# A change to a kernel

A Trainium2 kernel in raw Bass. Each change is traced through the code before it is run; then its result is given, and at the end why.

## The inputs

From the reference program:

~~~python
kernel_name = 'mk_flamingo_gated_d1_seqx_r4_d8d570'
~~~

The reference program's inputs, by name, type and shape:

~~~text
x: float32 [32, 256, 256]
ctx_1024: float32 [32, 77, 256]
mask_BxS2_if0: int32 [32, 77]
g_xattn: float32 [1]
g_ffn: float32 [1]
L0_xattn_W: float32 [256, 256]
L0_xattn_b: float32 [256]
L0_ffn_w_in: float32 [1024, 256]
L0_ffn_w_out: float32 [256, 512]
L0_ffn_w1: float32 [1024, 256]
L0_ffn_w2: float32 [8, 256, 512]
L0_ffn_wg: float32 [2, 256]
L0_ffn_we: float32 [8, 256]
L0_ffn_gb: float32 [2]
L0_ffn_eb: float32 [8]
~~~

## The kernel

This version passes the check below. Parts that the changes do not touch are left out, as marked.

~~~python
from contextlib import ExitStack
import concourse.bass as bass
from concourse import mybir
F = mybir.dt.float32
R = mybir.dt.float32r
BF = mybir.dt.bfloat16
I32 = mybir.dt.int32
ALU = mybir.AluOpType
ACT = mybir.ActivationFunctionType
AX = mybir.AxisListType.X
P = 128
NB, S, D, K = 32, 256, 256, 77
H, DH = 16, 16
G = 2
KR = 100
HID = 512
NE = 8
EPS = 1e-5
NEG = -1e30
# ... lines 20 to 25 stand in the diff
        self.count = {}
        self.lists = {e: [] for e in ("pe", "act", "dve", "pool", "sp")}
    def op(self, eng, fn, *waits, mark=True):
        ev = None
        if mark:
            self.count[eng] = self.count.get(eng, 0) + 1
            ev = (eng, self.count[eng])
        self.lists[eng].append((waits, fn, eng if mark else None, 1))
        return ev
    def dma(self, eng, sem, fn, *waits):
        self.count[sem] = self.count.get(sem, 0) + 16
        self.lists[eng].append((waits, fn, sem, 16))
        return (sem, self.count[sem])
    def emit(self, eng, e):
        seen = {}
        for waits, fn, sem, inc in self.lists[eng]:
# ... lines 42 to 49 left out
            if sem is not None:
# ... lines 51 to 54 left out
class Banks:
    def __init__(self, tensors):
        self.t = tensors
        self.free = [[] for _ in tensors]
        self.n = 0
    def take(self):
        i = self.n % len(self.t)
        self.n += 1
        waits = self.free[i]
        self.free[i] = []
        return self.t[i], i, waits
    def release(self, i, *evs):
        self.free[i] = list(evs)
def build(nc, A, out):
    ctx = ExitStack()
# ... lines 70 to 79 stand in the diff
        banks = [ctx.enter_context(nc.psum_tensor(f"bank{i}", [P, 512], F)) for i in range(8)]
        PA = Banks(banks[0:5])
        PF = Banks(banks[5:8])
        def sbs(c):
            def sb(name, shape, dt=F):
                return c.enter_context(nc.sbuf_tensor(name, shape, dt))
# ... lines 86 to 95 stand in the diff
        caus = sb("caus", [P, K])
        cauT = sb("cauT", [K, K], BF)
        mhalf = sb("mhalf", [P, 2])
        mkT = sb("mkT", [K, NB], I32)
        pbias = sb("pbias", [K, NB])
        brow = sb("brow", [P, D])
        lbias = sb("lbias", [10, 1])
        winh = sb("winh", [P, 2, 1024], R)
        winl = sb("winl", [P, 2, 1024], R)
        woh = sb("woh", [P, 4, D], R)
        wol = sb("wol", [P, 4, D], R)
        wth = sb("wth", [P, 2, D], R)
        wtl = sb("wtl", [P, 2, D], R)
        wgf = sb("wgf", [P, 2, 10])
# ... lines 110 to 124 stand in the diff
        mv = sb("mv", [P, 2, 2, 2])
# ... lines 126 to 144 stand in the diff
        x2l = sb("x2l", [P, 2, 2, 512], R)
        tt = sb("tt", [P, 512])
        gf = sb("gf", [P, 2, 512])
        gh = sb("gh", [P, 4, 512], R)
# ... lines 149 to 154 stand in the diff
            return pooled[0]
        c_id0 = pool(lambda e: e.memset(ident[:, :], 0.0))
        c_cz = pool(lambda e: e.memset(caus[:, :], 0.0))
        c_id = pool(lambda e: e.affine_select(out=ident[:, :], in_=ident[:, :], compare_op=ALU.not_equal,
                    fill=1.0, base=0, pattern=[[-1, P]], channel_multiplier=1), c_id0)
        c_ca = pool(lambda e: e.affine_select(out=caus[:, :], in_=caus[:, :], compare_op=ALU.is_ge,
                    fill=NEG, base=0, pattern=[[-1, K]], channel_multiplier=1), c_cz)
        c_idb = q.op("dve", lambda e: e.tensor_copy(identb[:, :], ident[:, :]), c_id)
        c_cat = pool(lambda e: e.memset(cauT[:, :], 0.0))
# ... lines 164 to 169 stand in the diff
        c_bd = pool(lambda e: e.affine_select(out=bd[:, :], in_=bd[:, :], compare_op=ALU.is_ge, fill=0.0,
                    base=15, pattern=[[16, 8]], channel_multiplier=-1), c_bd)
        c_ks0 = q.op("dve", lambda e: e.memset(Kst[0:96, :, :, :, :].bitcast(F), 0.0))
        c_ks1 = pool(lambda e: e.memset(Kst[96:KR, :, :, :, :].bitcast(F), 1.0))
        kp = Kst[96:KR, :, :, :, :].rearrange("r s g (p j) k -> r (s g p) j k", j=2)
        for j, rows in ((0, (1, 3)), (1, (0, 2))):
            for r in rows:
# ... lines 177 to 182 stand in the diff
        c_wg1 = q.op("dve", lambda e: e.memset(wgl[:, :, :].bitcast(F), 0.0))
        d_c = q.dma("sp", "cst", lambda e: e.dma_start(mkT[:, :], A["maskT"]))
        d_c = q.dma("sp", "cst", lambda e: e.dma_start(brow[:, :], A["L0_xattn_b"].partition_broadcast(P)))
        d_c = q.dma("sp", "cst", lambda e: e.dma_start(gx[:, 0:1], A["g_xattn"].partition_broadcast(P)))
        d_c = q.dma("sp", "cst", lambda e: e.dma_start(gx[:, 1:2], A["g_ffn"].partition_broadcast(P)))
        d_c = q.dma("sp", "cst", lambda e: e.dma_start(lbias[0:2, :], A["L0_ffn_gb"].rearrange("(n a) -> n a", a=1)))
# ... lines 189 to 194 stand in the diff
        d_w1 = q.dma("sp", "w1", lambda e: e.dma_start(
            stage[:, 2048:3072].rearrange("p (c n) -> p c n", c=4), A["woutT"].rearrange("(c p) n -> p c n", p=P)))
        d_w2 = q.dma("sp", "w2", lambda e: e.dma_start(
            stage[:, 3072:3584].rearrange("p (c n) -> p c n", c=2), A["WT"].rearrange("(c p) n -> p c n", p=P)))
        def split(src, hi, lo, *w):
            a = q.op("act", lambda e: e.activation(hi, src, ACT.Copy), *w)
            return q.op("dve", lambda e: e.tensor_tensor(lo, src, hi.bitcast(F), ALU.subtract), a, *w), a
        c_tg = q.op("act", lambda e: e.activation(tg[:, 0:2], gx[:, :], ACT.Tanh), d_c)
        c_tgh = q.op("dve", lambda e: e.tensor_scalar(tg[:, 2:3], tg[:, 1:2], 0.5, None, ALU.mult), c_tg)
        c_b = q.op("dve", lambda e: e.tensor_scalar(brow[:, :], brow[:, :], tg[:, 0:1], None, ALU.mult), c_tg, d_c)
        c_pb = q.op("dve", lambda e: e.tensor_scalar(pbias[:, :], mkT[:, :], 1.0, NEGP, ALU.is_equal, ALU.mult), d_c)
        w_g, _ = split(wgf[:, :, :], wgh[:, :, 0:10], wgl[:, :, 0:10], d_c, c_wg0, c_wg1)
        w_t, _ = split(stage[:, 3072:3584].rearrange("p (c n) -> p c n", c=2), wth[:, :, :], wtl[:, :, :], d_w2)
        w_in, _ = split(stage[:, 0:2048].rearrange("p (c n) -> p c n", c=2), winh[:, :, :], winl[:, :, :], d_w0)
        w_out, _ = split(stage[:, 2048:3072].rearrange("p (c n) -> p c n", c=4), woh[:, :, :], wol[:, :, :], d_w1)
        Pt_free = [w_out]
        E = {}
        def old(name, n, *k):
            return E[(name, n, *k)] if n >= 0 else None
# ... lines 214 to 279 left out
        def transposed(src, dh, dl, w, wdst):
            bk, i, free = PA.take()
            v = bk[:, :].rearrange("p (c t) -> p c t", c=2)
            for t in range(2):
                for c in range(2):
                    last = t == 1 and c == 1
# ... lines 286 to 292 left out
        def s1(b):
            s = b % 2
            src = xt[:, b % 2, :, :]
            n = norm(src, xn[:, :, :], 0, [E["x", b]], [old("xnT", b - 1)])
            E["xn", b] = n
            yield
            h, l, m = transposed(xn[:, :, :], xTh[:, s, :, :], xTl[:, s, :, :], [n],
                                 [old("xw", b - 2), old("mm", b - 2)])
            E["xnT", b] = m
            E["xTh", b] = h
            for k, t in ((0, xTh), (1, xTl)):
                d = q.dma("sp", f"xw{s}", lambda e, k=k, t=t: e.dma_start(
                    xd[s, k].rearrange("(c p) t -> p c t", p=P), t[:, s, :, :].bitcast(F)), h, l, old("xs", b - 2))
# ... lines 306 to 315 stand in the diff
        def s2(b):
            s, gi, g = b % 2, b // G, b % G
            ks = gi % 2
            for r, k in enumerate((0, 0, 1)):
                d = q.dma("sp", f"xs{s}", lambda e, r=r, k=k: e.dma_start(
                    Xs[32 * r:32 * r + 32, s, :, :].bitcast(F), xd[s, k].rearrange("(m r) t -> r m t", r=32)),
                    E["xw", b], old("sT", b - 2))
            E["xs", b] = d
            for t in range(2):
                for f in range(4):
                    bk, i, free = PA.take()
# ... lines 327 to 342 left out
            hi = q.op("dve", lambda e: e.tensor_copy(mcat[:, s, :, 0:2, :], v), n, old("mT", b - 2))
            lo = q.op("dve", lambda e: e.tensor_tensor(mcat[:, s, :, 2:4, :], v, mcat[:, s, :, 0:2, :].bitcast(F),
# ... lines 345 to 450 left out
        def ffn1(c):
# ... lines 452 to 454 left out
            for fc in range(4):
# ... lines 456 to 473 left out
                f_ = q.op("dve", lambda e, bb=bb, g2=g2: e.tensor_tensor(gf[:, g2, :], tt[:, :], bb[:, :], ALU.mult),
# ... lines 475 to 478 left out
                h_ = q.op("act", lambda e, fc=fc, g2=g2: e.activation(gh[:, fc, :], gf[:, g2, :], ACT.Copy), f_,
                          old("so", c - 1))
                l_ = pool(lambda e, fc=fc, g2=g2: e.tensor_tensor(
# ... lines 482 to 486 left out
            bk, i, free = PF.take()
            n = 0
            for cc in range(2):
# ... lines 490 to 494 left out
                if cc == 0:
                    yield
            E["lgm", c] = m
            a = q.op("act", lambda e, bk=bk: e.activation(lgT[:, :], bk[0:10, :], ACT.Identity, bias=lbias[:, 0:1]), m, d_c,
                     old("lgt", c - 1))
            PF.release(i, a)
            yield
            bk, i, free = PF.take()
            for t in range(4):
                m = q.op("pe", lambda e, t=t, bk=bk: e.transpose(
# ... lines 505 to 511 stand in the diff
            for hb in range(2):
                b = 2 * c + hb
                bk, i, free = PF.take()
                v = bk[:, :].rearrange("p (t n) -> p t n", t=2)
                for t in range(2):
                    o = hb * S + t * P
                    n = 0
                    for fc in range(4):
                        for x, w in ((gh, woh), (gh, wol), (gl, woh)):
                            m = q.op("pe", lambda e, t=t, fc=fc, x=x, w=w, n=n, o=o, v=v: e.matmul(
                                v[:, t, :], x[:, fc, o:o + P], w[:, fc, :], start=n == 0, stop=n == 11),
                                w_out, *parts[fc], *free, mark=t == 1 and n == 11)
                            n += 1
                        if fc == 1 or (fc == 3 and t == 0):
# ... lines 526 to 538 stand in the diff
            gens = [(f(i - n), at) for n, f, at in SLOTS if 0 <= i - n < NB]
            if i % 2 == 0 and i < NB:
                gens.append((kv(i // 2), (0, 2, 4, 6, 8)))
            for slot in range(10):
                for g_, at in gens:
                    if slot in at:
                        next(g_)
                while done[0] < PIECES * (10 * (i - 5) + slot - LATE) // 20:
                    next(behind, None)
                    done[0] += 1
            for g_, at in gens:
                assert next(g_, "end") == "end"
            if i % 2 == 1 and i < NB - 1:
                kv_load(i // 2 + 1)
# ... lines 553 to 563 stand in the diff
        for _ in shared:
            pass
        end1 = [(n, v) for n, v in q.count.items()]
        ph1.close()
        ph2 = ExitStack()
# ... lines 569 to 736 stand in the diff
        def _(e):
            q.emit("sp", e)
        @block.scalar
        def _(e):
            q.emit("act", e)
        @block.vector
        def _(e):
            q.emit("dve", e)
        @block.gpsimd
        def _(e):
            q.emit("pool", e)
        @block.tensor
        def _(e):
            q.emit("pe", e)
def kernel(**inputs):
# ... lines 752 to 754 left out
    from concourse.bass_utils import run_bass_kernel_spmd as _run
    a = {k: _np.asarray(v) for k, v in inputs.items()}
    arrays = {k: a[k] for k in ("x", "ctx_1024", "mask_BxS2_if0", "g_xattn", "g_ffn", "L0_xattn_b", "L0_ffn_gb",
                                "L0_ffn_eb")}
    arrays["maskT"] = a["mask_BxS2_if0"].T
    arrays["ctxT"] = a["ctx_1024"].transpose(0, 2, 1)
    arrays["WT"] = a["L0_xattn_W"].T
    arrays["winT"] = a["L0_ffn_w_in"].T
    arrays["woutT"] = a["L0_ffn_w_out"].T
    arrays["w1T"] = a["L0_ffn_w1"].T
# ... lines 765 to 770 stand in the diff
        v = _np.ascontiguousarray(v)
        ins[f"in_{n}"] = v
        aps[n] = nc.dram_tensor(f"in_{n}", v.shape, _mybir.dt.from_np(v.dtype), kind="ExternalInput").ap()
    o = nc.dram_tensor("out_0", (NB, S, D), _mybir.dt.float32, kind="ExternalOutput").ap()
    build(nc, aps, o)
    r = _run(nc, [ins], core_ids=[0])
    return r.results[0]["out_0"]
~~~

## The check

Each version is built for the chip and then run in the instruction-level simulator with its race detector on. The run must end, and the outputs must be finite and agree with the reference within bounds. A version can fail by a data race, a semaphore race, a deadlock, NaN or inf, wrong values, a read of memory that it has not written, or a refusal by the build. The simulator fills memory that was never written with NaN and refuses most reads of bytes that still belong to an earlier tile.

## Change 1, to the kernel above

~~~diff
--- before.py
+++ after.py
@@ -20,6 +20,10 @@
 NEGP = -3e38
 PIECES = 27
 LATE = 1
+NT = NB * S
+NC = 12
+NTILE = 76
+NPAD = 96
 class Queues:
     def __init__(self, sems):
         self.sems = sems
@@ -70,10 +74,11 @@
     with ctx:
         names = ["pe", "act", "dve", "pool", "w0", "w1", "w2", "w3", "cst", "gl", "wst", "mk0", "mk1", "kf0", "kf1", "vf0", "vf1",
                  "kd0", "kd1", "x0", "x1", "x2", "xs0", "xs1", "mt0", "mt1", "xw0", "xw1", "mw0", "mw1", "kw0", "kw1", "xr0", "xr1", "xr2", "xr3", "xr4", "yn0", "yn1", "yr0", "yr1",
-                 "ly0", "ly1", "o0", "o1", "wa", "wb"]
+                 "ly0", "ly1", "ly2", "o0", "o1", "wa", "wb", "pre", "sc", "rc"]
         sems = {n: ctx.enter_context(nc.semaphore("s_" + n)) for n in names}
         q = Queues(sems)
-        y = nc.dram_tensor("y_dram", (NB * S, 2 * D), F, kind="Internal").ap()
+        y = nc.dram_tensor("y_dram", (NT + 1, 2 * D), F, kind="Internal").ap()
+        tab = nc.dram_tensor("tab_dram", (NC * NT + NPAD * P, 4), F, kind="Internal").ap()
         xd = nc.dram_tensor("xd_dram", (2, 2, D, S), F, kind="Internal").ap()
         md = nc.dram_tensor("md_dram", (2, 32, S), F, kind="Internal").ap()
         kdr = nc.dram_tensor("kd_dram", (2, 2, G, D, K), F, kind="Internal").ap()
@@ -86,10 +91,22 @@
             return sb
         sb = sbs(ctx)
         ident = sb("ident", [P, P])
-        LG = sb("LG", [P, 64, 10])
+        w2a = sb("w2a", [P, NE * 4 * 2 * D], R)
+        Pt = sb("Pt", [P, H, S])
+        onesb = sb("onesb", [P, P], BF)
+        Cc = sb("Cc", [P, 9, NC], BF)
         gx = sb("gx", [P, 2])
         tg = sb("tg", [P, 3])
-        ones8 = sb("ones8", [P, 2])
+        used = [0]
+        def carve(rows, shape):
+            n = 1
+            for k in shape:
+                n *= k
+            v = w2a[0:rows, used[0]:used[0] + n]
+            used[0] += n
+            names = "abcd"[0:len(shape)]
+            return v.rearrange("p (" + " ".join(names) + ") -> p " + " ".join(names),
+                               **{names[i]: shape[i] for i in range(len(shape))})
         ph1 = ExitStack()
         sb = sbs(ph1)
         identb = sb("identb", [P, P], BF)
@@ -110,15 +127,14 @@
         wgh = sb("wgh", [P, 2, P], R)
         wgl = sb("wgl", [P, 2, P], R)
         mk = sb("mk", [P, 2, G, K], I32)
-        rmf = sb("rmf", [P, K])
         rmb = sb("rmb", [P, 2, 2, K], BF)
         kf = sb("kf", [P, 2 * G, K])
         khi = sb("khi", [P, 2 * G, K], R)
         klo = sb("klo", [P, 2 * G, K], R)
         vf = sb("vf", [K, G, D])
         Vau = sb("Vau", [K, 2, G, H, 32])
-        Kst = sb("Kst", [KR, 2, G, H, K], R)
-        Kbd = sb("Kbd", [P, 2, G, H, K], R)
+        Kst = carve(KR, [2, G, H, K])
+        Kbd = carve(P, [2, G, H, K])
         xt = sb("xt", [P, 2, 2, D])
         bd = sb("bd", [P, 8])
         st = sb("st", [P, 2, 2, 6])
@@ -126,19 +142,18 @@
         ve = sb("ve", [P, 2, 2])
         rs = sb("rs", [P, 2, 2])
         xn = sb("xn", [P, 2, D])
-        xTh = sb("xTh", [P, 2, 2, S], R)
+        xTh = carve(P, [2, 2, S])
         xTl = sb("xTl", [P, 2, 2, S], R)
-        Xs = sb("Xs", [KR, 2, 8, S], R)
+        Xs = carve(KR, [2, 8, S])
         mx = sb("mx", [P, 2, 2, H])
         mneg = sb("mneg", [P, 2, 2, H])
         mcat = sb("mcat", [P, 2, 2, 4, 8], R)
         mT = sb("mT", [32, 2, S], R)
-        Pt = sb("Pt", [P, H, S])
         OT = sb("OT", [P, 4, S])
         rden = sb("rden", [P, 2, H])
         att = sb("att", [P, 2, H, DH])
-        aTh = sb("aTh", [P, 2, S], R)
-        aTl = sb("aTl", [P, 2, S], R)
+        aTh = carve(P, [2, S])
+        aTl = carve(P, [2, S])
         x1 = sb("x1", [P, 5, 2, D])
         xn2 = sb("xn2", [P, 2, D])
         x2h = sb("x2h", [P, 2, 2, 512], R)
@@ -149,6 +164,18 @@
         gl = sb("gl", [P, 4, 512], R)
         res = sb("res", [P, 2, 2, D])
         lgT = sb("lgT", [10, 512])
+        LG = sb("LG", [P, 4, 4, 10])
+        upb = sb("upb", [P, P], BF)
+        io12 = sb("io12", [P, NC])
+        l4 = sb("l4", [P, 8, 4])
+        ge4 = sb("ge4", [P, 8, 4])
+        s4t = sb("s4t", [P, 8, 4])
+        c6 = sb("c6", [P, 8, 6])
+        R1 = sb("R1", [P, 8, 8])
+        OH = sb("OH", [P, 8, NC], BF)
+        OHR = sb("OHR", [P, 8, NC])
+        rec = sb("rec", [P, 8, 4])
+        slot = sb("slot", [P, 8], I32)
         pooled = [None]
         def pool(fn, *waits):
             pooled[0] = q.op("pool", fn, pooled[0], *waits)
@@ -164,6 +191,9 @@
         c_cat = pool(lambda e: e.affine_select(out=cauT[:, :], in_=cauT[:, :], compare_op=ALU.is_ge,
                      fill=NEGP, base=0, pattern=[[1, K]], channel_multiplier=-1), c_cat)
         c_mh = pool(lambda e: e.memset(mhalf[:, :], -0.5))
+        c_up = pool(lambda e: e.memset(upb[:, :], 1.0))
+        c_up = pool(lambda e: e.affine_select(out=upb[:, :], in_=upb[:, :], compare_op=ALU.is_ge, fill=0.0,
+                    base=-1, pattern=[[1, P]], channel_multiplier=-1), c_up)
         c_bd = pool(lambda e: e.memset(bd[:, :], 1.0))
         c_bd = pool(lambda e: e.affine_select(out=bd[:, :], in_=bd[:, :], compare_op=ALU.is_ge, fill=0.0,
                     base=0, pattern=[[-16, 8]], channel_multiplier=1), c_bd)
@@ -177,6 +207,13 @@
                 c_ks1 = pool(lambda e, j=j, r=r: e.affine_select(
                     out=kp[:, :, j, :], in_=kp[:, :, j, :].bitcast(F), compare_op=ALU.not_equal, fill=0.0,
                     base=-r, pattern=[[0, 2 * G * 8], [0, K]], channel_multiplier=1), c_ks1)
+        c_on = q.op("dve", lambda e: e.memset(onesb[:, :], 1.0))
+        c_on = q.op("dve", lambda e: e.memset(Cc[:, 0, :], 0.0))
+        c_rc = q.op("dve", lambda e: e.memset(rec[:, :, :], 0.0))
+        pre = OHR[:, :, :].rearrange("p a c -> p (a c)")
+        c_pr = q.op("dve", lambda e: e.memset(pre, 0.0))
+        c_pr = q.op("dve", lambda e: e.memset(pre.rearrange("p (n c) -> p n c", c=4)[:, :, 0:1].bitcast(I32), NT), c_pr)
+        c_zr = q.op("dve", lambda e: e.memset(res[0:1, 0, :, :], 0.0))
         c_va = q.op("dve", lambda e: e.memset(Vau[:, :, :, :, :], 0.0))
         c_va1 = q.op("dve", lambda e: e.memset(Vau[:, :, :, :, 16:17], 1.0), c_va)
         c_wg0 = q.op("dve", lambda e: e.memset(wgh[:, :, :].bitcast(F), 0.0))
@@ -189,6 +226,7 @@
         d_c = q.dma("sp", "cst", lambda e: e.dma_start(lbias[2:10, :], A["L0_ffn_eb"].rearrange("(n a) -> n a", a=1)))
         d_c = q.dma("sp", "cst", lambda e: e.dma_start(wgf[:, :, 0:2], A["wgT"].rearrange("(c p) n -> p c n", p=P)))
         d_c = q.dma("sp", "cst", lambda e: e.dma_start(wgf[:, :, 2:10], A["weT"].rearrange("(c p) n -> p c n", p=P)))
+        d_c = q.dma("sp", "cst", lambda e: e.dma_start(io12[:, :], A["io12"].partition_broadcast(P)))
         stage = Pt[:, :, :].rearrange("p h s -> p (h s)")
         d_w0 = q.dma("sp", "w0", lambda e: e.dma_start(
             stage[:, 0:2048].rearrange("p (c n) -> p c n", c=2), A["winT"].rearrange("(c p) n -> p c n", p=P)))
@@ -306,10 +344,9 @@
             E["xw", b] = d
             gi, g = b // G, b % G
             ks = gi % 2
-            pm = q.op("dve", lambda e: e.tensor_scalar(rmf[:, :], mk[:, ks, g, :], 1.0, NEG, ALU.is_equal, ALU.mult),
-                      E["mk", gi], old("rm", b - 1))
-            a = q.op("dve", lambda e: e.tensor_copy(rmb[:, s, 1, :], rmf[:, :]), pm, old("mm", b - 2))
-            a = q.op("dve", lambda e: e.tensor_tensor(rmb[:, s, 0, :], rmf[:, :], caus[:, :], ALU.add), pm, c_ca,
+            a = q.op("dve", lambda e: e.tensor_scalar(rmb[:, s, 1, :], mk[:, ks, g, :], 1.0, NEG, ALU.is_equal,
+                                                      ALU.mult), E["mk", gi], old("mm", b - 2))
+            a = q.op("dve", lambda e: e.tensor_tensor(rmb[:, s, 0, :], rmb[:, s, 1, :], caus[:, :], ALU.add), a, c_ca,
                      old("mm", b - 2))
             E["rm", b] = a
             yield
@@ -505,7 +542,7 @@
                     bk[:, 16 * t:16 * t + 10], lgT[:, t * P:(t + 1) * P], ident[0:10, 0:10]), a, *free, mark=t == 3)
             E["lgt", c] = m
             cp = q.op("dve", lambda e, bk=bk: e.tensor_copy(
-                LG[:, 4 * c:4 * c + 4, :], bk[:, 0:64].rearrange("p (t n) -> p t n", t=4)[:, :, 0:10]), m)
+                LG[:, c % 4, :, :], bk[:, 0:64].rearrange("p (t n) -> p t n", t=4)[:, :, 0:10]), m, last_route[0])
             E["LG", c] = cp
             PF.release(i, cp)
             yield
@@ -526,13 +563,107 @@
                             yield
                 r = q.op("dve", lambda e, hb=hb, b=b, v=v: e.scalar_tensor_tensor(
                     res[:, hb, :, :], v, tg[:, 2:3], x1[:, b % 5, :, :], ALU.mult, ALU.add), m, E["x1", b],
-                    old("yr", b - 2))
+                    old("yr", b - 2), d_z)
                 E["res", b] = r
                 PF.release(i, r)
                 E["yr", b] = q.dma("sp", f"yr{hb}", lambda e, hb=hb, b=b: e.dma_start(
                     y[b * S:(b + 1) * S, D:2 * D].rearrange("(t p) d -> p t d", p=P), res[:, hb, :, :]), r)
                 yield
             E["so", c] = m
+        last_route = [None]
+        ranked = []
+        def route(t0, J):
+            lg = LG[:, :, :, :].rearrange("p c t n -> p (c t) n")[:, t0 % 16:t0 % 16 + J, :]
+            chain = [last_route[0]]
+            def v(fn, *w):
+                chain[0] = q.op("dve", fn, chain[0], *w)
+                return chain[0]
+            def r(i):
+                return R1[:, i, 0:J]
+            def four(x):
+                return x.unsqueeze(2).broadcast_to([P, J, 4])
+            l4_, e4, s4_, c_ = l4[:, 0:J, :], ge4[:, 0:J, :], s4t[:, 0:J, :], c6[:, 0:J, :]
+            v(lambda e: e.tensor_tensor(r(0), lg[:, :, 1], lg[:, :, 0], ALU.is_gt), E["LG", (t0 + J - 1) // 4], d_z)
+            v(lambda e: e.tensor_tensor(r(1), lg[:, :, 1], lg[:, :, 0], ALU.subtract))
+            v(lambda e: e.scalar_tensor_tensor(r(2), r(1), -1.0, r(1), ALU.mult, ALU.min))
+            a = q.op("act", lambda e: e.activation(r(1), r(2), ACT.Exp), chain[0])
+            v(lambda e: e.tensor_scalar(r(3), r(0), -1.0, 1.0, ALU.mult, ALU.add))
+            v(lambda e: e.tensor_tensor(l4_, lg[:, :, 2:6], four(r(3)), ALU.mult))
+            v(lambda e: e.tensor_tensor(e4, lg[:, :, 6:10], four(r(0)), ALU.mult))
+            yield
+            v(lambda e: e.tensor_tensor(l4_, l4_, e4, ALU.add))
+            v(lambda e: e.tensor_reduce(r(2), l4_, AX, ALU.max))
+            v(lambda e: e.tensor_tensor(e4, l4_, four(r(2)), ALU.subtract))
+            a = q.op("act", lambda e: e.activation(e4, e4, ACT.Exp), chain[0], a)
+            v(lambda e: e.tensor_tensor(c_[:, :, 0:3], l4_[:, :, 0:1].broadcast_to([P, J, 3]), l4_[:, :, 1:4], ALU.is_ge))
+            v(lambda e: e.tensor_tensor(c_[:, :, 3:5], l4_[:, :, 1:2].broadcast_to([P, J, 2]), l4_[:, :, 2:4], ALU.is_ge))
+            v(lambda e: e.tensor_tensor(c_[:, :, 5:6], l4_[:, :, 2:3], l4_[:, :, 3:4], ALU.is_ge))
+            yield
+            v(lambda e: e.tensor_tensor(s4_[:, :, 0], c_[:, :, 0], c_[:, :, 1], ALU.add))
+            v(lambda e: e.tensor_tensor(s4_[:, :, 0], s4_[:, :, 0], c_[:, :, 2], ALU.add))
+            v(lambda e: e.tensor_scalar(s4_[:, :, 0], s4_[:, :, 0], 2.0, None, ALU.is_ge))
+            v(lambda e: e.tensor_tensor(s4_[:, :, 1], c_[:, :, 3], c_[:, :, 4], ALU.add))
+            v(lambda e: e.tensor_tensor(s4_[:, :, 1], s4_[:, :, 1], c_[:, :, 0], ALU.subtract))
+            v(lambda e: e.tensor_scalar(s4_[:, :, 1], s4_[:, :, 1], 1.0, None, ALU.is_ge))
+            v(lambda e: e.tensor_tensor(s4_[:, :, 2], c_[:, :, 5], c_[:, :, 1], ALU.subtract))
+            v(lambda e: e.tensor_tensor(s4_[:, :, 2], s4_[:, :, 2], c_[:, :, 3], ALU.is_ge))
+            yield
+            v(lambda e: e.tensor_tensor(s4_[:, :, 3], c_[:, :, 2], c_[:, :, 4], ALU.add))
+            v(lambda e: e.tensor_tensor(s4_[:, :, 3], s4_[:, :, 3], c_[:, :, 5], ALU.add))
+            v(lambda e: e.tensor_scalar(s4_[:, :, 3], s4_[:, :, 3], 1.0, None, ALU.is_le))
+            v(lambda e: e.scalar_tensor_tensor(r(4), s4_[:, :, 2], 2.0, s4_[:, :, 1], ALU.mult, ALU.add))
+            v(lambda e: e.scalar_tensor_tensor(r(4), s4_[:, :, 3], 4.0, r(4), ALU.mult, ALU.add))
+            v(lambda e: e.tensor_scalar(r(4), r(4), -1.0, 5.0, ALU.add, ALU.min))
+            v(lambda e: e.tensor_scalar(r(4), r(4), 0.0, None, ALU.max))
+            v(lambda e: e.scalar_tensor_tensor(r(4), r(0), 6.0, r(4), ALU.mult, ALU.add))
+            o = OH[:, 0:J, :]
+            v(lambda e: e.tensor_tensor(o, r(4).unsqueeze(2).broadcast_to([P, J, NC]),
+                                        io12[:, :].unsqueeze(1).broadcast_to([P, J, NC]), ALU.is_equal), d_c)
+            yield
+            if ranked:
+                jp = ranked[-1]
+                v(lambda e: e.tensor_copy(Cc[:, 0, :], Cc[:, jp, :]))
+            for j in range(J):
+                v(lambda e, j=j: e.tensor_tensor(Cc[:, j + 1, :], Cc[:, j, :], OH[:, j, :], ALU.add), c_on)
+            ranked.append(J)
+            bk, i, free = PF.take()
+            ps = bk[:, 0:J * NC]
+            q.op("pe", lambda e: e.matmul(ps, upb[:, :], o.rearrange("p j c -> p (j c)"), start=True, stop=False),
+                 c_up, c_on, chain[0], *free, mark=False)
+            m = q.op("pe", lambda e: e.matmul(ps, onesb[:, :], Cc[:, 0:J, :].rearrange("p j c -> p (j c)"),
+                                              start=False, stop=True))
+            v(lambda e: e.tensor_reduce(r(5), e4, AX, ALU.add), a)
+            v(lambda e: e.scalar_tensor_tensor(r(1), r(1), 1.0, r(5), ALU.add, ALU.mult))
+            v(lambda e: e.reciprocal(r(1), r(1)))
+            v(lambda e: e.tensor_scalar(r(1), r(1), tg[:, 2:3], None, ALU.mult))
+            v(lambda e: e.tensor_tensor(e4, e4, four(r(1)), ALU.mult))
+            v(lambda e: e.tensor_tensor(e4, e4, s4_, ALU.mult))
+            yield
+            oh = OHR[:, 0:J, :]
+            v(lambda e: e.tensor_tensor(oh, ps.rearrange("p (j c) -> p j c", c=NC), o, ALU.mult), m)
+            PF.release(i, chain[0])
+            v(lambda e: e.tensor_reduce(r(5), oh, AX, ALU.add))
+            place = v(lambda e: e.scalar_tensor_tensor(slot[:, 0:J], r(4), float(NT), r(5), ALU.mult, ALU.add),
+                      E.get("sc"))
+            yield
+            for col, order in ((1, (0, 1, 2)), (2, (3, 2, 1))):
+                k0, k1, k2 = order
+                v(lambda e, k1=k1, k2=k2: e.scalar_tensor_tensor(
+                    r(6), s4_[:, :, k1], -1.0, e4[:, :, k2], ALU.add, ALU.mult))
+                v(lambda e, k1=k1: e.tensor_tensor(r(6), e4[:, :, k1], r(6), ALU.subtract))
+                v(lambda e, k0=k0: e.scalar_tensor_tensor(r(6), s4_[:, :, k0], -1.0, r(6), ALU.add, ALU.mult))
+                v(lambda e, k0=k0, col=col: e.tensor_tensor(rec[:, 0:J, col], e4[:, :, k0], r(6), ALU.subtract),
+                  E.get("sc"))
+            last_route[0] = chain[0]
+            tok = pool(lambda e: e.iota(rec[:, 0:J, 0:1].bitcast(I32), pattern=[[P, J], [0, 1]], base=t0 * P,
+                                        channel_multiplier=1), E.get("sc"), c_rc)
+            yield
+            for j in range(J):
+                d = q.dma("pool", "sc", lambda e, j=j: e.indirect_dma_start(
+                    tab, bass.IndirectOffsetOnAxis(ap=slot[:, j:j + 1], axis=0), rec[:, j, :], None,
+                    bounds_check=NC * NT - 1, oob_is_err=False), place, last_route[0], tok, d_z)
+            E["sc"] = d
+            yield
         SLOTS = ((3, s4, (0, 3, 6)), (2, s3, (0, 1, 2, 3, 4, 5, 6, 8, 9)), (1, s2, (0, 2, 4, 6, 9)), (0, s1, (1, 5)))
         done = [0]
         def step(i, behind):
@@ -553,11 +684,25 @@
             if i + 2 < NB:
                 load_x(i + 2)
         def behind():
+            rt = iter(())
             for c in range(NB // 2):
-                yield from ffn1(c)
+                mine = c % 2 == 0 and c < NB // 2 - 2
+                for _ in ffn1(c):
+                    if not mine and ("LG", c) in E:
+                        mine = True
+                        for _ in rt:
+                            pass
+                        rt = route(4 * c, 4) if c >= NB // 2 - 2 else route(4 * c - 4, 8)
+                    next(rt, None)
+                    yield
+            for _ in rt:
+                pass
         load_x(0)
         load_x(1)
         kv_load(0)
+        d_z = q.dma("sp", "pre", lambda e: e.dma_start(y[NT:NT + 1, :], res[0:1, 0, :, :].rearrange("p t d -> p (t d)")), c_zr)
+        d_z = q.dma("sp", "pre", lambda e: e.dma_start(
+            tab.rearrange("(p k r) c -> p k (r c)", p=P, r=24), pre.unsqueeze(1).broadcast_to([P, 36, 96])), c_pr)
         shared = behind()
         for i in range(NB + 5):
             step(i, shared)
@@ -569,168 +714,173 @@
         sb = sbs(ph2)
         w1h = sb("w1h", [P, 2, 1024], R)
         w1l = sb("w1l", [P, 2, 1024], R)
-        w2h = sb("w2h", [P, 4, NE, D], R)
-        w2l = sb("w2l", [P, 4, NE, D], R)
-        wst = sb("wst", [P, 2, 2048])
-        yt = sb("yt", [P, 2, 4, 512])
-        z2h = sb("z2h", [P, 2, 512], R)
-        z2l = sb("z2l", [P, 2, 512], R)
+        yt = sb("yt", [P, 3, 4, 512])
+        z2h = sb("z2h", [P, 2, 2, 512], R)
+        z2l = sb("z2l", [P, 2, 2, 512], R)
         tt2 = sb("tt2", [P, 512])
         uu2 = sb("uu2", [P, 512])
         gf2 = sb("gf2", [P, 2, 512])
-        gh2 = sb("gh2", [P, 4, 512], R)
-        gl2 = sb("gl2", [P, 4, 512], R)
-        ot = sb("ot", [P, 2, 4, D])
-        W8 = sb("W8", [P, 64, NE])
-        T1 = sb("T1", [P, 24, 64])
-        T8 = sb("T8", [P, 3, 64, NE])
+        gh2 = sb("gh2", [P, 2, 4, 512], R)
+        gl2 = sb("gl2", [P, 2, 4, 512], R)
+        ot = sb("ot", [P, 8, D])
+        rt = sb("rt", [P, NTILE, 4])
+        sel = sb("sel", [1, 4, NTILE])
+        cnt = sb("cnt", [1, NC])
+        ci = sb("ci", [1, 2, NC], I32)
+        en = sb("en", [1, NC])
+        big = sb("big", [1, 2, NTILE, NC])
+        tv = sb("tv", [1, 4, NTILE])
+        ti = sb("ti", [1, NTILE], I32)
+        ei = sb("ei", [1, NTILE, 2], I32)
         PB = Banks(banks)
-        parts = [("w1", 0)] + [("w2", f) for f in range(4)]
-        for n, (kind, f) in enumerate(parts):
-            s = n % 2
-            if kind == "w1":
-                src = A["w1T"].rearrange("(c p) n -> p c n", p=P)
-                dst = wst[:, s, :].rearrange("p (c n) -> p c n", c=2)
-                hi, lo = w1h[:, :, :], w1l[:, :, :]
-            else:
-                src = A["w2T"][:, f * P:(f + 1) * P, :].rearrange("e p n -> p e n")
-                dst = wst[:, s, :].rearrange("p (c n) -> p c n", c=NE)
-                hi, lo = w2h[:, f, :, :], w2l[:, f, :, :]
-            d = q.dma("sp", "wa" if s == 0 else "wb", lambda e, src=src, dst=dst: e.dma_start(dst, src),
-                      *(end1 if n < 2 else [E["wsp", n - 2]]))
-            l, a = split(dst, hi, lo, d, *end1)
-            E["wsp", n] = l
-        w_all = l
-        nt = 64
-        l2 = LG[:, :, 0:2]
-        l8 = LG[:, :, 2:10].rearrange("p t (g k) -> p t g k", g=2)
+        for bi in range(8):
+            PB.release(bi, *end1)
+        w2v = w2a[:, :].rearrange("p (e f h d) -> p e f h d", e=NE, f=4, h=2)
+        stg = Pt[:, :, :].rearrange("p h s -> p (h s)")
+        d_s = q.dma("sp", "cst", lambda e: e.dma_start(sel[:, :, :], A["sel"].unsqueeze(0)), *end1)
+        bk, bi, free = PB.take()
+        jl = ranked[-1]
+        m = q.op("pe", lambda e, bk=bk: e.matmul(bk[:, 0:NC], onesb[:, :], Cc[:, jl, :], start=True, stop=True), *free)
         chain = [None]
         def v(fn, *w):
             chain[0] = q.op("dve", fn, chain[0], *w)
             return chain[0]
-        def T(i):
-            return T1[:, 2 * i:2 * i + 2, :].rearrange("p g t -> p t g")
-        ge = T8[:, 0, :, :].rearrange("p t (g k) -> p t g k", g=2)
-        wn = T8[:, 1, :, :].rearrange("p t (g k) -> p t g k", g=2)
-        w8 = W8[:, :, :].rearrange("p t (g k) -> p t g k", g=2)
-        v(lambda e: e.tensor_tensor(T1[:, 22, :], l2[:, :, 1], l2[:, :, 0], ALU.is_gt), *end1)
-        v(lambda e: e.tensor_tensor(T1[:, 23, :], l2[:, :, 1], l2[:, :, 0], ALU.subtract))
-        v(lambda e: e.scalar_tensor_tensor(T1[:, 21, :], T1[:, 23, :], -1.0, T1[:, 23, :], ALU.mult, ALU.min))
-        a = q.op("act", lambda e: e.activation(T1[:, 20, :], T1[:, 21, :], ACT.Exp), chain[0])
-        v(lambda e: e.tensor_scalar(T1[:, 20, :], T1[:, 20, :], 1.0, None, ALU.add), a)
-        v(lambda e: e.tensor_copy(T(9)[:, :, 1], T1[:, 22, :]))
-        v(lambda e: e.tensor_scalar(T(9)[:, :, 0], T1[:, 22, :], -1.0, 1.0, ALU.mult, ALU.add))
-        v(lambda e: e.tensor_reduce(T(0), l8, AX, ALU.max))
-        v(lambda e: e.tensor_tensor(ge, l8, T(0).unsqueeze(3).broadcast_to([P, nt, 2, 4]), ALU.subtract))
-        a = q.op("act", lambda e: e.activation(ge, ge, ACT.Exp), chain[0])
-        v(lambda e: e.tensor_reduce(T(1), ge, AX, ALU.add), a)
-        v(lambda e: e.tensor_tensor(T(1), T(1), T1[:, 20, :].unsqueeze(2).broadcast_to([P, nt, 2]), ALU.mult))
-        v(lambda e: e.reciprocal(T(1), T(1)))
-        v(lambda e: e.tensor_tensor(T(1), T(1), T(9), ALU.mult))
-        v(lambda e: e.tensor_scalar(T(1), T(1), tg[:, 2:3], None, ALU.mult))
-        pair = {}
-        for n, (i, j) in enumerate([(0, 1), (0, 2), (0, 3), (1, 2), (1, 3), (2, 3)]):
-            pair[i, j] = T(2 + n)
-            v(lambda e, i=i, j=j: e.tensor_tensor(pair[i, j], l8[:, :, :, i], l8[:, :, :, j], ALU.is_ge))
-        for k in range(4):
-            first = True
-            for (i, j), c_ in pair.items():
-                if k not in (i, j):
-                    continue
-                if first:
-                    if i == k:
-                        v(lambda e, k=k, c_=c_: e.tensor_copy(wn[:, :, :, k], c_))
-                    else:
-                        v(lambda e, k=k, c_=c_: e.tensor_scalar(wn[:, :, :, k], c_, -1.0, 1.0, ALU.mult, ALU.add))
-                    first = False
-                elif i == k:
-                    v(lambda e, k=k, c_=c_: e.tensor_tensor(wn[:, :, :, k], wn[:, :, :, k], c_, ALU.add))
-                else:
-                    v(lambda e, k=k, c_=c_: e.scalar_tensor_tensor(wn[:, :, :, k], wn[:, :, :, k], 1.0, c_, ALU.add,
-                                                                   ALU.subtract))
-        v(lambda e: e.tensor_scalar(wn, wn, 2.0, None, ALU.is_ge))
-        v(lambda e: e.tensor_tensor(wn, wn, ge, ALU.mult))
-        routed = v(lambda e: e.tensor_tensor(w8, wn, T(1).unsqueeze(3).broadcast_to([P, nt, 2, 4]), ALU.mult))
-        def load_y(c):
-            E["y", c] = q.dma("sp", f"ly{c % 2}", lambda e: e.dma_start(
-                yt[:, c % 2, :, :], y[c * 512:(c + 1) * 512, :].rearrange("(t p) d -> p t d", p=P)),
-                *end1, old("acc", c - 2), old("z", c - 2))
-        def ffn2(c):
+        v(lambda e, bk=bk: e.tensor_scalar(ci[:, 0, :], bk[0:1, 0:NC], float(P - 1), None, ALU.add), m)
+        PB.release(bi, chain[0])
+        v(lambda e: e.tensor_scalar(ci[:, 1, :], ci[:, 0, :], 7, None, ALU.arith_shift_right))
+        v(lambda e: e.tensor_copy(en[:, :], ci[:, 1, :]))
+        for k in range(1, NC):
+            v(lambda e, k=k: e.tensor_tensor(en[:, k:k + 1], en[:, k:k + 1], en[:, k - 1:k], ALU.add))
+        past, prod = big[:, 0, :, :], big[:, 1, :, :]
+        def tiles(x):
+            return x.unsqueeze(1).broadcast_to([1, NTILE, NC])
+        v(lambda e: e.tensor_tensor(past, sel[:, 0, :].unsqueeze(2).broadcast_to([1, NTILE, NC]), tiles(en[:, :]),
+                                    ALU.is_ge), d_s)
+        v(lambda e: e.tensor_reduce(tv[:, 0, :], past, AX, ALU.add))
+        v(lambda e: e.tensor_tensor(prod, past, tiles(en[:, :]), ALU.mult))
+        v(lambda e: e.tensor_reduce(tv[:, 1, :], prod, AX, ALU.max))
+        v(lambda e: e.scalar_tensor_tensor(tv[:, 0, :], tv[:, 0, :], float(NT // P), sel[:, 0, :], ALU.mult, ALU.add))
+        c_ti = v(lambda e: e.tensor_tensor(ti[:, :], tv[:, 0, :], tv[:, 1, :], ALU.subtract))
+        v(lambda e: e.tensor_tensor(prod, past, tiles(sel[:, 1, 0:NC]), ALU.mult))
+        v(lambda e: e.tensor_reduce(ei[:, :, 0], prod, AX, ALU.add))
+        v(lambda e: e.tensor_tensor(prod, past, tiles(sel[:, 2, 0:NC]), ALU.mult))
+        v(lambda e: e.tensor_reduce(tv[:, 2, :], prod, AX, ALU.add))
+        c_ei = v(lambda e: e.tensor_scalar(ei[:, :, 1], tv[:, 2, :], 1.0, None, ALU.add))
+        NG = NTILE // 4
+        for c in range(NG):
+            for t in range(4):
+                k = 4 * c + t
+                def load(e, k=k):
+                    at = e.value_load(ti[0:1, k:k + 1], min_val=0, max_val=(NC * NT) // P + NTILE - 1)
+                    return e.dma_start(rt[:, k, :], tab.rearrange("(k p) c -> k p c", p=P)[
+                        bass.ds(at, 1), :, :].rearrange("o p c -> (o p) c"))
+                E["rt", c] = q.dma("sp", "rc", load, c_ti, E["sc"])
+        d = q.dma("sp", "wa", lambda e: e.dma_start(
+            stg[:, 0:2048].rearrange("p (c n) -> p c n", c=2), A["w1T"].rearrange("(c p) n -> p c n", p=P)), *end1)
+        w1_ready, _ = split(stg[:, 0:2048].rearrange("p (c n) -> p c n", c=2), w1h[:, :, :], w1l[:, :, :], d, *end1)
+        for x in range(NE):
+            h = 2048 + 1024 * (x % 2)
+            d = q.dma("sp", "wb", lambda e, x=x, h=h: e.dma_start(
+                stg[:, h:h + 1024].rearrange("p (f d) -> p f d", f=4), A["w2T"][x].rearrange("(f p) d -> p f d", p=P)),
+                *end1, old("w2s", x - 2))
+            E["w2s", x], _ = split(stg[:, h:h + 1024].rearrange("p (f d) -> p f d", f=4), w2v[:, x, :, 0, :],
+                                   w2v[:, x, :, 1, :], d, *end1)
+        w2_ready = E["w2s", NE - 1]
+        def gather(c, t):
+            E["y", c, t] = q.dma("pool", f"ly{c % 3}", lambda e: e.indirect_dma_start(
+                yt[:, c % 3, t, :], None, y, bass.IndirectOffsetOnAxis(ap=rt[:, 4 * c + t, 0:1].bitcast(I32), axis=0),
+                bounds_check=NT, oob_is_err=True), E["rt", c], old("acc", c - 3, t), *end1)
+        def trans(c, t2):
             s = c % 2
-            for t2 in range(2):
+            bk, i, free = PB.take()
+            vv = bk[:, :].rearrange("p (c t) -> p c t", c=2)
+            for t in range(2):
+                for cc in range(2):
+                    m = q.op("pe", lambda e, t=t, cc=cc, vv=vv: e.transpose(
+                        vv[:, cc, t * P:(t + 1) * P], yt[:, c % 3, 2 * t2 + t, cc * P:(cc + 1) * P], ident[:, :]),
+                        E["y", c, 2 * t2 + t], *free, mark=t == 1 and cc == 1)
+            dh, dl = z2h[:, s, :, t2 * S:(t2 + 1) * S], z2l[:, s, :, t2 * S:(t2 + 1) * S]
+            h = q.op("act", lambda e, dh=dh, vv=vv: e.activation(dh, vv, ACT.Copy), m, old("hid2", c - 2), *end1)
+            l = q.op("dve", lambda e, dh=dh, dl=dl, vv=vv: e.tensor_tensor(dl, vv, dh.bitcast(F), ALU.subtract),
+                     h, old("hid2", c - 2))
+            PB.release(i, l, h)
+            E["z", c, t2] = (h, l)
+        def hidden(c, fc):
+            s = c % 2
+            (ba, ia, fa), (bb, ib, fb) = PB.take(), PB.take()
+            for bk, free, off in ((ba, fa, fc * P), (bb, fb, 512 + fc * P)):
+                n = 0
+                for cc in range(2):
+                    for w, x in ((w1h, z2h), (w1h, z2l), (w1l, z2h)):
+                        m = q.op("pe", lambda e, cc=cc, w=w, x=x, n=n, off=off, bk=bk: e.matmul(
+                            bk[:, :], w[:, cc, off:off + P], x[:, s, cc, :], start=n == 0, stop=n == 5),
+                            w1_ready, *E["z", c, 0], *E["z", c, 1], *free, mark=n == 5)
+                        n += 1
+                if bk is ba:
+                    ma = m
+            g2 = fc % 2
+            t_ = q.op("act", lambda e: e.activation(tt2[:, :], ba[:, :], ACT.Tanh, scale=0.5), ma, E.get("u2"))
+            u_ = q.op("dve", lambda e: e.scalar_tensor_tensor(
+                uu2[:, :], tt2[:, :], 1.0, ba[:, :], ALU.add, ALU.mult), t_, E.get("gf2"))
+            E["u2"] = u_
+            f_ = q.op("dve", lambda e: e.tensor_tensor(gf2[:, g2, :], uu2[:, :], bb[:, :], ALU.mult),
+                      u_, m, E.get(("glo2", g2)))
+            E["gf2"] = f_
+            PB.release(ia, u_, t_)
+            PB.release(ib, f_)
+            before = [old("so2", c - 2, t) for t in range(4)]
+            h_ = q.op("act", lambda e: e.activation(gh2[:, s, fc, :], gf2[:, g2, :], ACT.Copy), f_, *before)
+            l_ = pool(lambda e: e.tensor_tensor(
+                gl2[:, s, fc, :], gf2[:, g2, :], gh2[:, s, fc, :].bitcast(F), ALU.subtract), h_, *before)
+            E["glo2", g2] = l_
+            E["g", c, fc] = (h_, l_)
+            E["hid2", c] = m
+        def experts(c, t):
+            s = c % 2
+            k = 4 * c + t
+            o = k % 8
+            acc = None
+            for n_ in range(2):
+                val = {}
+                def expert(e, n_=n_, val=val):
+                    val[0] = e.value_load(ei[0:1, k, n_:n_ + 1], min_val=0, max_val=NE - 1)
+                q.op("pe", expert, c_ei, mark=False)
                 bk, i, free = PB.take()
-                vv = bk[:, :].rearrange("p (c t) -> p c t", c=2)
-                for t in range(2):
-                    for cc in range(2):
-                        m = q.op("pe", lambda e, t=t, cc=cc, vv=vv, t2=t2: e.transpose(
-                            vv[:, cc, t * P:(t + 1) * P], yt[:, s, 2 * t2 + t, cc * P:(cc + 1) * P], ident[:, :]),
-                            E["y", c], *free, mark=t == 1 and cc == 1)
-                dh, dl = z2h[:, :, t2 * S:(t2 + 1) * S], z2l[:, :, t2 * S:(t2 + 1) * S]
-                h = q.op("act", lambda e, dh=dh, vv=vv: e.activation(dh, vv, ACT.Copy), m, old("hid2", c - 1), *end1)
-                l = q.op("dve", lambda e, dh=dh, dl=dl, vv=vv: e.tensor_tensor(dl, vv, dh.bitcast(F), ALU.subtract), h)
-                PB.release(i, l, h)
-            E["z", c] = m
-            for fc in range(4):
-                (ba, ia, fa), (bb, ib, fb) = PB.take(), PB.take()
-                for bk, free, off in ((ba, fa, fc * P), (bb, fb, 512 + fc * P)):
-                    n = 0
-                    for cc in range(2):
-                        for w, x in ((w1h, z2h), (w1h, z2l), (w1l, z2h)):
-                            m = q.op("pe", lambda e, cc=cc, w=w, x=x, n=n, off=off, bk=bk: e.matmul(
-                                bk[:, :], w[:, cc, off:off + P], x[:, cc, :], start=n == 0, stop=n == 5),
-                                w_all, h, l, *free, mark=n == 5)
-                            n += 1
-                    if bk is ba:
-                        ma = m
-                g2 = fc % 2
-                t_ = q.op("act", lambda e, ba=ba: e.activation(tt2[:, :], ba[:, :], ACT.Tanh, scale=0.5), ma,
-                          E.get("u2"))
-                u_ = q.op("dve", lambda e, ba=ba: e.scalar_tensor_tensor(
-                    uu2[:, :], tt2[:, :], 1.0, ba[:, :], ALU.add, ALU.mult), t_, E.get("gf2"))
-                E["u2"] = u_
-                f_ = q.op("dve", lambda e, bb=bb, g2=g2: e.tensor_tensor(gf2[:, g2, :], uu2[:, :], bb[:, :], ALU.mult),
-                          u_, m, E.get(("glo2", g2)))
-                E["gf2"] = f_
-                PB.release(ia, u_, t_)
-                PB.release(ib, f_)
-                h_ = q.op("act", lambda e, fc=fc, g2=g2: e.activation(gh2[:, fc, :], gf2[:, g2, :], ACT.Copy), f_,
-                          old("so2", c - 1))
-                l_ = pool(lambda e, fc=fc, g2=g2: e.tensor_tensor(
-                    gl2[:, fc, :], gf2[:, g2, :], gh2[:, fc, :].bitcast(F), ALU.subtract), h_, old("so2", c - 1))
-                E["glo2", g2] = l_
-            E["hid2", c] = m
+                vv = bk[:, :].rearrange("p (h d) -> p h d", h=2)
+                for fc in range(4):
+                    w = [c_ei, w2_ready, *E["g", c, fc], *free]
+                    q.op("pe", lambda e, fc=fc, vv=vv, val=val: e.matmul(
+                        vv, gh2[:, s, fc, t * P:(t + 1) * P],
+                        w2v[:, bass.ds(val[0], 1), fc, :, :].rearrange("p o h d -> p (o h) d"),
+                        start=fc == 0, stop=False, skip_group_check=True), *w, mark=False)
+                    m = q.op("pe", lambda e, fc=fc, vv=vv, val=val: e.matmul(
+                        vv[:, 0, :], gl2[:, s, fc, t * P:(t + 1) * P],
+                        w2v[:, bass.ds(val[0], 1), fc, 0, :].rearrange("p o d -> p (o d)"),
+                        start=False, stop=fc == 3, skip_group_check=True), *w, mark=fc == 3)
+                for h in range(2):
+                    src = yt[:, c % 3, t, D:2 * D] if n_ == 0 and h == 0 else ot[:, o, :]
+                    acc = q.op("dve", lambda e, vv=vv, h=h, n_=n_, src=src: e.scalar_tensor_tensor(
+                        ot[:, o, :], vv[:, h, :], rt[:, k, 1 + n_:2 + n_], src, ALU.mult, ALU.add),
+                        m, acc, E["y", c, t], E["rt", c], old("st", k - 8))
+                PB.release(i, acc)
+            E["so2", c, t] = m
+            E["acc", c, t] = acc
+            E["st", k] = q.dma("pool", f"o{o % 2}", lambda e: e.indirect_dma_start(
+                out.rearrange("b s d -> (b s) d"), bass.IndirectOffsetOnAxis(ap=rt[:, k, 0:1].bitcast(I32), axis=0),
+                ot[:, o, :], None, bounds_check=NT - 1, oob_is_err=False), acc)
+        for c in range(3):
             for t in range(4):
-                acc = None
-                for ep in range(4):
-                    bk, i, free = PB.take()
-                    vv = bk[:, :].rearrange("p (e n) -> p e n", e=2)
-                    n = 0
-                    for fc in range(4):
-                        for x, w in ((gh2, w2h), (gh2, w2l), (gl2, w2h)):
-                            m = q.op("pe", lambda e, t=t, fc=fc, x=x, w=w, n=n, vv=vv, ep=ep: e.matmul(
-                                vv, x[:, fc, t * P:(t + 1) * P], w[:, fc, 2 * ep:2 * ep + 2, :],
-                                start=n == 0, stop=n == 11), l_, *free, mark=n == 11)
-                            n += 1
-                    for k in range(2):
-                        e_ = 2 * ep + k
-                        src = yt[:, s, t, D:2 * D] if e_ == 0 else ot[:, s, t, :]
-                        acc = q.op("dve", lambda e, vv=vv, k=k, e_=e_, t=t, src=src: e.scalar_tensor_tensor(
-                            ot[:, s, t, :], vv[:, k, :], W8[:, 4 * c + t, e_:e_ + 1], src, ALU.mult, ALU.add),
-                            m, acc, routed, E["y", c], old("st", c - 2))
-                    PB.release(i, acc)
-            E["so2", c] = m
-            E["acc", c] = acc
-            E["st", c] = q.dma("sp", f"o{s}", lambda e: e.dma_start(
-                out.rearrange("b s d -> (b s) d")[c * 512:(c + 1) * 512, :].rearrange("(t p) d -> p t d", p=P),
-                ot[:, s, :, :]), acc)
-        load_y(0)
-        load_y(1)
-        for bi in range(8):
-            PB.release(bi, *end1)
-        for c in range(16):
-            ffn2(c)
-            if c + 2 < 16:
-                load_y(c + 2)
+                gather(c, t)
+        for c in range(-2, NG):
+            for k in range(4):
+                if 0 <= c + 1 < NG:
+                    hidden(c + 1, k)
+                if 0 <= c + 2 < NG and k in (1, 2):
+                    trans(c + 2, k - 1)
+                if 0 <= c:
+                    experts(c, k)
+                    if c + 3 < NG:
+                        gather(c + 3, k)
         ph2.close()
         block = ctx.enter_context(nc.Block())
         @block.sync
@@ -765,6 +915,14 @@
     arrays["w2T"] = a["L0_ffn_w2"].transpose(0, 2, 1)
     arrays["wgT"] = a["L0_ffn_wg"].T
     arrays["weT"] = a["L0_ffn_we"].T
+    pairs = [(4 * g + i, 4 * g + j) for g in range(2) for i, j in ((0, 1), (0, 2), (1, 2), (0, 3), (1, 3), (2, 3))]
+    pairs.append(pairs[-1])
+    sel = _np.zeros((4, NTILE), _np.float32)
+    sel[0] = _np.arange(NTILE)
+    for k in range(2):
+        sel[1 + k, 0:NC] = _np.diff([p_[k] for p_ in pairs])
+    arrays["sel"] = sel
+    arrays["io12"] = _np.arange(NC, dtype=_np.float32)
     nc = _bacc.Bacc("TRN2", target_bir_lowering=False, num_devices=1)
     ins, aps = {}, {}
     for n, v in arrays.items():
~~~

### Trace

1. Hunks in diff order.
- Constants NT=8192, NC=12, NTILE=76, NPAD=96; semaphores ly2, pre, sc, rc; DRAM `tab` and one more row of `y`.
- `w2a`, `Pt`, `onesb`, `Cc` join the outer context; Kst, Kbd, xTh, Xs, aTh, aTl are carved from `w2a`.
- `rmf` goes; LG becomes a four-slot ring; routing scratch appears (l4, ge4, R1, OH, OHR, rec, slot).
- Constants `upb`, `onesb`, `pre`, a zero row in `res`, `io12`.
- s1 mask built in `rmb`; the LG copy waits `last_route[0]`; `res` waits `d_z`.
- New `route`: DVE chain, two ACT Exp, two matmuls in a PF bank, scatters on `sc`.
- `behind` interleaves route with ffn1; `pre` DMAs.
- Phase 2 is rewritten: tile table, `rc` loads, gathers on `ly0..2`, dynamic expert matmuls, scatter stores on `o0/o1`.
- Host adds `sel`, `io12`.

2. Does the carve fit? Floats: Kst 4928, Kbd 4928, xTh 1024, Xs 4096, aTh 512, aTl 512, in all 16000 of 8·4·2·256 = 16384. Phase 1 bytes per partition: outer 82924 (w2a 65536, Pt 16384, ident 512, onesb 256, Cc 216, gx and tg 20); identb through wgf 30762; wgh through mv 22088; ve through slot about 75376. The sum is about 211150 against about 212,800 usable. It fits by under 2 KiB, small padding aside. Phase 2 is about 201.5 KB.

3. Prefill. `tab` has 98304 + 12288 = 110592 rows = 128·36·24, and 24·4 = 96 floats match `pre`. `pre` aliases OHR, and `res` row 0 supplies the zero row. Are they overwritten early? The first route op and each `res` write wait `d_z` (pre ≥ 32, the total of both DMAs), which closes it.

4. LG ring. Can the copy for c overwrite a slot being routed? Slot c%4 last held c-4. Route (c-4, c-3), or its neighbour pair, was drained before the next route began, and `last_route[0]` is the end of a later route in the same DVE chain. For c=13, t0=48 gives slots 0..7; c=14 gives 8..11; c=15 gives 12..15. No slice passes 16.

5. Ranking. `upb` keeps j-p-1 ≥ 0, a strict prefix; Cc holds per-partition counts up to 64, exact in bf16. The first matmul starts and the second accumulates in the same bank. Cc[:,0] is rewritten only after the previous route's `oh` waited on `m`. Sound.

6. The two ACT operations inside `route`. Traced order:
- DVE writes r(2) = min(-r1, r1).
- `a = q.op("act", lambda e: e.activation(r(1), r(2), ACT.Exp), chain[0])` reads r(2) on ScalarE and writes r(1).
- DVE: r(3), l4_, e4, then yield, l4_ add, then `v(lambda e: e.tensor_reduce(r(2), l4_, AX, ALU.max))`, which writes r(2) again.
`v` adds only `chain[0]`, which is always a DVE event. `a` is waited by the second Exp, and by DVE only at the later `v(... r(5), e4 ..., a)`. So the question is whether the DVE overwrite of R1[:,2,0:J] is ordered after the ACT read of it.

7. Could a DVE wait placed between the segments by other generators order it? ACT is strict FIFO, so any DVE instruction waiting on a later ACT count would close the pair. The last trip tests this: c=15. `step` runs i = 0..36; s4 is the last other stage and ends at i-3 = 31, so i=34. At the start of i=35 the quota is 27·299//20 = 403 pieces; at 27 pieces each, c=15 begins at about piece 405. So c=15 runs in i=35, 36 and the final drain, with no s1..s4 operations beside it.

8. Within ffn1(15): E["LG",15] is set and the next statement after the release is `yield`. `behind` then makes route(60,4) and calls `next(rt)`, tracing segment 1 (R1 slice [P,4]). ffn1 resumes with hb=0: PF.take, then matmuls for t=0, fc=0 and 1, on PE only, then yield at `if fc == 1`. `next(rt)` traces segment 2. The DVE queue therefore holds e4 mult, l4 add, reduce into r(2) consecutively, each waiting only on DVE. Nothing carries the Exp's completion to DVE. The pair, ACT read of r(2) and DVE write of r(2), is unordered: a write-after-read race.

9. Does r(1) suffer likewise? DVE reads r(1) only after `v(... r(5) ..., a)`, where `a` is by then the second Exp, later in ACT order. e4 is rewritten by DVE after that same wait. Only r(2) is open.

10. Phase 2 addresses. ti max 843 ≤ 863; sentinel rows carry index 8192, inside `y`'s extra row, and the final scatter drops it by bounds. The two matmuls of an expert (512 columns hi and lo, then 256) stay in one bank with one start. Operands look sound.

11. Semaphores in phase 2. All 76 table loads issue on `rc` with no wait between them, yet E["rt",0] is rc ≥ 64. The Trainium skill's DMA page says completion is not FIFO per issuing engine, and that two DMAs in flight on one semaphore let a wait pass early. The same shape shows in `wb` (x=0 and x=1 both in flight, the split of x=0 waiting 16), `ly{c % 3}` (four gathers with separate waits) and `o{o % 2}` (a wait for k-8 while k-6, k-4, k-2 may be in flight). The earlier version gave such slots separate semaphores. This is a second fault, if same-queue sharing is counted against the kernel.

12. Weighing. The R1 conflict lies in phase 1, recurs in routes, and for c=15 has no incidental closer on the printed lines. The shared semaphores come later, after `end1`. The forecast is a data race on R1[:,2,:] between ScalarE's Exp and VectorE's max reduction, with a semaphore race as the next likely report.

Verdict before the run: it fails with a data race (chance of passing: 12 in 100).

### Result

The version was refused by the build.

~~~text
ValueError: Not accumulating in float32! This might be a precision bug. Fix or silence `with nc.allow_low_precision(reason=...):`
  line 892, in build: @block.vector
  line 894, in _: q.emit("dve", e)
  line 53, in emit: ins = fn(e)
  line 765, in <lambda>: v(lambda e: e.tensor_reduce(ei[:, :, 0], prod, AX, ALU.add))
~~~

## Trying a fix

The build stops while it emits the `vector` block: line 765 asks for `tensor_reduce(ei[:, :, 0], prod, AX, ALU.add)`, a sum whose output is not float32. The change declares `ei` as `sb("ei", [1, NTILE, 2], I32)`, while `prod` and `tv` are float32, so this reduction alone adds into an int32 output. The sums are small expert numbers, exact in either type, but the rule goes by the output's dtype. The repair tried here sums in float32 and converts afterwards. Row 3 of `tv`, declared `[1, 4, NTILE]`, is used nowhere in the printed code, so the sum goes there and a `tensor_copy` fills `ei`, as the second expert already does through `tv[:, 2, :]` and `tensor_scalar`. The other printed add reductions write `tv` or `R1`, both float32, and need no change.

~~~diff
--- before.py
+++ after.py
@@ -763,5 +763,6 @@
         c_ti = v(lambda e: e.tensor_tensor(ti[:, :], tv[:, 0, :], tv[:, 1, :], ALU.subtract))
         v(lambda e: e.tensor_tensor(prod, past, tiles(sel[:, 1, 0:NC]), ALU.mult))
-        v(lambda e: e.tensor_reduce(ei[:, :, 0], prod, AX, ALU.add))
+        v(lambda e: e.tensor_reduce(tv[:, 3, :], prod, AX, ALU.add))
+        v(lambda e: e.tensor_copy(ei[:, :, 0], tv[:, 3, :]))
         v(lambda e: e.tensor_tensor(prod, past, tiles(sel[:, 2, 0:NC]), ALU.mult))
         v(lambda e: e.tensor_reduce(tv[:, 2, :], prod, AX, ALU.add))
~~~

The sum now lands in float32 and the copy only converts exact integers between 0 and 7. It joins the VectorE chain, so `c_ei` still covers both columns of `ei`, and no space is added. The refusal should go. It hid the rest of the build, the Pool and TensorE blocks included, and the simulator run. The unordered overwrite of `R1` row 2 and the shared `rc`, `wb`, `ly` and `o` semaphores remain, so a race report is the likelier outcome. Chance of passing: 17 in 100.

The patched version failed with a data race.

~~~text
RaceCondition: Single-core race (core 0)
WRITE(R1) without proper synchronization with prior op READ(R1) which is Activation instruction #140, but this WRITE is only synchronized with Activation instructions through #138.
Prior Instruction I-2414 : ACT Activation wait:S[s_dve]>=328 out=[dt.float32@R1_set+8:[[64, 128], [1, 8]]] in=[dt.float32@R1_set+16:[[64, 128], [1, 8]], 0, 1, 0] func=ActivationFunctionType.Exp  update:S[s_act]++1
Current Instruction I-4683 : DVE TensorReduce wait:S[s_dve]>=332 out=[dt.float32@R1_set+16:[[64, 128], [1, 8]]] in=[dt.float32@l4_set:[[32, 128], [4, 8], [1, 4]]] op=AluOpType.max axis=AxisListType.X  update:S[s_dve]++1
~~~

### A second try, on top of the first

The run shows the first fault gone; a second one that it hid now appears, the one of steps 6 to 8. In `route`, `a` is the first Exp, I-2414, Activation #140: it waits `s_dve` 328, reads `r(2)` at `R1`+16 and writes `r(1)` at +8. DVE I-4683, the max reduction, writes +16 with a wait for `s_dve` 332 alone, so its knowledge of ScalarE ends at #138. `v` adds only the DVE chain. The reduction can wait for `a`; the first other use of `a` is the second Exp. Step 11 names a further fault, also mended: waits on `rc`, `wb`, `ly` and `o` counts that later transfers can fill. The `rc` and `ly` waits move to the last transfer of their batch; `w2T` loads alternate on `w0` and `w1`; each `ot` slot gets its own semaphore.

~~~diff
--- before.py
+++ after.py
@@ -75,5 +75,5 @@
         names = ["pe", "act", "dve", "pool", "w0", "w1", "w2", "w3", "cst", "gl", "wst", "mk0", "mk1", "kf0", "kf1", "vf0", "vf1",
                  "kd0", "kd1", "x0", "x1", "x2", "xs0", "xs1", "mt0", "mt1", "xw0", "xw1", "mw0", "mw1", "kw0", "kw1", "xr0", "xr1", "xr2", "xr3", "xr4", "yn0", "yn1", "yr0", "yr1",
-                 "ly0", "ly1", "ly2", "o0", "o1", "wa", "wb", "pre", "sc", "rc"]
+                 "ly0", "ly1", "ly2", "o0", "o1", "o2", "o3", "o4", "o5", "o6", "o7", "wa", "pre", "sc", "rc"]
         sems = {n: ctx.enter_context(nc.semaphore("s_" + n)) for n in names}
         q = Queues(sems)
@@ -593,5 +593,5 @@
             yield
             v(lambda e: e.tensor_tensor(l4_, l4_, e4, ALU.add))
-            v(lambda e: e.tensor_reduce(r(2), l4_, AX, ALU.max))
+            v(lambda e: e.tensor_reduce(r(2), l4_, AX, ALU.max), a)
             v(lambda e: e.tensor_tensor(e4, l4_, four(r(2)), ALU.subtract))
             a = q.op("act", lambda e: e.activation(e4, e4, ACT.Exp), chain[0], a)
@@ -776,5 +776,7 @@
                     return e.dma_start(rt[:, k, :], tab.rearrange("(k p) c -> k p c", p=P)[
                         bass.ds(at, 1), :, :].rearrange("o p c -> (o p) c"))
-                E["rt", c] = q.dma("sp", "rc", load, c_ti, E["sc"])
+                d_rt = q.dma("sp", "rc", load, c_ti, E["sc"])
+        for c in range(NG):
+            E["rt", c] = d_rt
         d = q.dma("sp", "wa", lambda e: e.dma_start(
             stg[:, 0:2048].rearrange("p (c n) -> p c n", c=2), A["w1T"].rearrange("(c p) n -> p c n", p=P)), *end1)
@@ -782,5 +784,5 @@
         for x in range(NE):
             h = 2048 + 1024 * (x % 2)
-            d = q.dma("sp", "wb", lambda e, x=x, h=h: e.dma_start(
+            d = q.dma("sp", f"w{x % 2}", lambda e, x=x, h=h: e.dma_start(
                 stg[:, h:h + 1024].rearrange("p (f d) -> p f d", f=4), A["w2T"][x].rearrange("(f p) d -> p f d", p=P)),
                 *end1, old("w2s", x - 2))
@@ -800,5 +802,5 @@
                     m = q.op("pe", lambda e, t=t, cc=cc, vv=vv: e.transpose(
                         vv[:, cc, t * P:(t + 1) * P], yt[:, c % 3, 2 * t2 + t, cc * P:(cc + 1) * P], ident[:, :]),
-                        E["y", c, 2 * t2 + t], *free, mark=t == 1 and cc == 1)
+                        E["y", c, 3], *free, mark=t == 1 and cc == 1)
             dh, dl = z2h[:, s, :, t2 * S:(t2 + 1) * S], z2l[:, s, :, t2 * S:(t2 + 1) * S]
             h = q.op("act", lambda e, dh=dh, vv=vv: e.activation(dh, vv, ACT.Copy), m, old("hid2", c - 2), *end1)
@@ -863,9 +865,9 @@
                     acc = q.op("dve", lambda e, vv=vv, h=h, n_=n_, src=src: e.scalar_tensor_tensor(
                         ot[:, o, :], vv[:, h, :], rt[:, k, 1 + n_:2 + n_], src, ALU.mult, ALU.add),
-                        m, acc, E["y", c, t], E["rt", c], old("st", k - 8))
+                        m, acc, E["y", c, 3], E["rt", c], old("st", k - 8))
                 PB.release(i, acc)
             E["so2", c, t] = m
             E["acc", c, t] = acc
-            E["st", k] = q.dma("pool", f"o{o % 2}", lambda e: e.indirect_dma_start(
+            E["st", k] = q.dma("pool", f"o{o}", lambda e: e.indirect_dma_start(
                 out.rearrange("b s d -> (b s) d"), bass.IndirectOffsetOnAxis(ap=rt[:, k, 0:1].bitcast(I32), axis=0),
                 ot[:, o, :], None, bounds_check=NT - 1, oob_is_err=False), acc)
~~~

The reduction now follows the ScalarE read of `R1` row 2, and no cycle arises, since that Exp waits only for earlier DVE work. Every gather of a group is issued before its first transpose, so waiting for the fourth cannot deadlock. `w0` and `w1` are reused only after `end1`, and five more semaphores stay below the 256 on the core, of which some are reserved. What remains is phase 2: dynamic expert slices, indirect transfers and routing values that no run has yet confirmed. Passing is somewhat likelier than not. Chance of passing: 62 in 100.

The patched version passed the check.

The run confirms that the refusal and the reported race are gone; the patched version was not run on a chip. The patch cures both. Its `rc`, `w0`/`w1`, `ly` and `o` edits were never run apart, so neither their need nor their share is proven. The `rc` edit makes the first gather wait for all 76 table loads. A max reduction into an unused row of `R1` would need no wait on `a`.

## Why change 1 failed

The builder requires an add reduction to accumulate in float32, unless the code silences the check with `nc.allow_low_precision`; the rule comes from the message. Before the change the one printed add reduction of phase 2 wrote T(1), a float32 view, and no printed reduction summed into an integer tile.

The second rule is write-after-read: a VectorE write needs a wait that covers ScalarE's earlier read of the same bytes. The earlier routing kept these apart, with the Exp input in T1[:, 21, :] and the maxima in T(0).

The refusal comes while the program is being built, so nothing was simulated.

On a chip. The build refuses this version, so no program exists and nothing reaches a chip.

The trace in hindsight. Step 10 went wrong: it closed its look at the phase 2 operands with "Operands look sound" and never compared the output dtype of each reduction with its declaration. Both lines are printed, and the float32 detour for `ei[:, :, 1]` stands two and three lines below. Step 12 then ranked a schedule fault ahead of any build rule.

Steps 6 to 8 were right about the race on r(2), which showed once the build passed. The report has slices of 8, so it struck a two-chunk route; step 8's case of c=15, with slices of 4, was not the one reported.

Step 11's shared semaphores were never reported by a run. The patched version mended them together with the race, so no run shows whether they would have failed.

To carry over. When a change adds reductions with `ALU.add`, look up the declared dtype of each output tile: an output that is not float32, such as the integer `ei`, is refused by the builder before any ordering question arises, unless the code stands under `nc.allow_low_precision`. A refusal also hides every race behind it, so a race already traced should be kept in view for the next run.
